# A change to a kernel

A Trainium2 kernel in raw Bass. Each change is traced through the code before it is run; then its result is given, and at the end why.

## The inputs

From the reference program:

~~~python
kernel_name = 'mk_decoder_postln_d2_seqx_r4_8d17c4'
~~~

The reference program's inputs, by name, type and shape:

~~~text
x: float32 [8, 256, 256]
ctx_768: float32 [8, 256, 192]
mask_BxS_bf1: bool [8, 256]
mask_BxS2_bf1: bool [8, 256]
L0_attn_in_proj_w: float32 [1024, 256]
L0_attn_conv_w: float32 [512, 1, 4]
L0_attn_conv_b: float32 [512]
L0_attn_x_proj_w: float32 [33, 512]
L0_attn_dt_proj_w: float32 [512, 1]
L0_attn_dt_proj_b: float32 [512]
L0_attn_A_log: float32 [512, 16]
L0_attn_D: float32 [512]
L0_attn_out_proj_w: float32 [256, 512]
L0_xattn_Wq: float32 [256, 512]
L0_xattn_Wk: float32 [192, 512]
L0_xattn_Wv: float32 [192, 512]
L0_xattn_Wo: float32 [512, 256]
L0_xattn_bo: float32 [256]
L0_ffn_gate_w: float32 [16, 256]
L0_ffn_w1: float32 [16, 256, 1024]
L0_ffn_w2: float32 [16, 1024, 256]
L1_attn_ln1_scale: float32 [256]
L1_attn_ln1_bias: float32 [256]
L1_attn_wq: float32 [256, 16, 16]
L1_attn_wk: float32 [256, 16, 16]
L1_attn_wv: float32 [256, 16, 16]
L1_attn_wo: float32 [16, 16, 256]
L1_attn_ln2_scale: float32 [256]
L1_attn_ln2_bias: float32 [256]
L1_attn_w1: float32 [256, 1024]
L1_attn_b1: float32 [1024]
L1_attn_w2: float32 [1024, 256]
L1_attn_b2: float32 [256]
L1_xattn_Wq: float32 [256, 128]
L1_xattn_Wk: float32 [192, 128]
L1_xattn_Wv: float32 [192, 256]
L1_xattn_W_film_in: float32 [256, 512]
L1_xattn_b_film_in: float32 [512]
L1_xattn_W_film_out: float32 [256, 512]
L1_xattn_b_film_out: float32 [512]
L1_xattn_g_norm_in: float32 [256]
L1_xattn_b_norm_in: float32 [256]
L1_xattn_g_norm_out: float32 [256]
L1_xattn_b_norm_out: float32 [256]
L1_xattn_g_ffn: float32 [256]
L1_xattn_b_ffn: float32 [256]
L1_xattn_W1: float32 [256, 1024]
L1_xattn_b1: float32 [1024]
L1_xattn_W2: float32 [1024, 256]
L1_xattn_b2: float32 [256]
L1_xattn_log_dt: float32 [256]
L1_xattn_A_re: float32 [256, 64]
L1_xattn_A_im: float32 [256, 64]
L1_xattn_C_re: float32 [256, 64]
L1_xattn_C_im: float32 [256, 64]
L1_xattn_D_skip: float32 [256]
L1_xattn_mod_gate: float32 []
L1_ffn_w_q: float32 [256, 2048]
L1_ffn_bn_gamma: float32 [2048]
L1_ffn_bn_beta: float32 [2048]
L1_ffn_keys: float32 [8, 64, 2, 128]
L1_ffn_down_embed: float32 [4096, 256]
L1_ffn_up_embed: float32 [4096, 256]
~~~

## The kernel

This version passes the check below. Parts that the changes do not touch are left out, as marked.

~~~python
from contextlib import ExitStack, contextmanager
import numpy as np
import concourse.bass as bass
from concourse import mybir
P = 128
B, S, D = 8, 256, 256
T = B * S
NT = T // P
KD = D // P
G4 = 512
F32 = mybir.dt.float32
BF16 = mybir.dt.bfloat16
# ... lines 13 to 2186 left out
def finish_gram(nc, name, X, Z, XT, ident, XC, GS, residual, affine, needs):
    LATE = 4
    with Stage(nc, name) as st:
# ... lines 2190 to 2204 left out
        stats2_ready = st.sem("stats2_ready")
        std2_ready = st.sem("std2_ready")
        normed2 = st.sem("normed2")
        turned = st.sem("turned")
        turned_read = st.sem("turned_read")
        row_ready = st.sem("row_ready")
        row_copied = st.sem("row_copied")
        ones_ready = st.sem("ones_ready")
        centered = st.sem("centered")
        gram_ready = st.sem("gram_ready")
        dve_chain = st.sem("dve_chain")
        pool_chain = st.sem("pool_chain")
        with st.block() as block:
            @block.tensor
            def _(pe):
                def turn(t):
                    pe.wait_ge(normed2, t + 1)
                    if t >= 2:
                        pe.wait_ge(turned_read, t - 1)
                    for k in range(KD):
                        ins = pe.transpose(TP[:, t % 2, k * P:(k + 1) * P], X[:, t, k * P:(k + 1) * P], ident[:, 0:P])
                    ins.then_inc(turned, 1)
                    if t == 0:
                        pe.matmul(RP[:, 0:D], ident[:, ONES:ONES + P], X[:, 0, :], start=True, stop=True)
                        for k in range(KD):
                            ins = pe.matmul(RC[:, k:k + 1], X[:, 0, k * P:(k + 1) * P], ident[:, ONES:ONES + 1], start=True, stop=True)
                        ins.then_inc(row_ready, 1)
                def gram(t):
                    if t == 0:
                        pe.wait_ge(ones_ready, 1)
                    pe.wait_ge(centered, t + 1)
                    for m in range(KD):
                        ins = pe.matmul(GP[:, m, 0:GW_], XC[:, t, m * P:(m + 1) * P], XC[:, t, 0:GW_], start=(t == 0), stop=(t == NT - 1))
                    return ins
                needs.wait(pe)
                for t in range(NT + LATE + 1):
                    if t < NT:
                        if t >= 2:
                            pe.wait_ge(residual_read, t - 1)
                        residual(pe, t, R[:, t % 2, 0:D]).then_inc(residual_ready, 1)
                    if 0 <= t - LATE < NT:
                        turn(t - LATE)
                    if t > LATE:
                        ins = gram(t - LATE - 1)
                ins.then_inc(gram_ready, 1)
            @block.vector
            def _(v):
                ch = Chain(v, dve_chain)
                def total(t):
                    v.wait_ge(residual_ready, t + 1)
                    v.tensor_tensor(Z[:, t, :], R[:, t % 2, 0:D], Z[:, t, :], ALU.add).then_inc(residual_read, 1)
                    v.wait_ge(residual_read, t + 1)
                    ch.link(v.bn_stats(raw[:, 0, t % 2, :], Z[:, t, :]))
                    v.bn_aggr(MV[:, 0, t, :], raw[:, 0, t % 2, :]).then_inc(stats_ready, 1)
                def norm(t):
                    v.wait_ge(stats_ready, t + 1)
                    v.wait_ge(std_ready, t + 1)
                    ch.link(v.reciprocal(RS[:, 0, t:t + 1], RS[:, 0, t:t + 1]))
                    v.tensor_scalar(Z[:, t, :], Z[:, t, :], MV[:, 0, t, 0:1], RS[:, 0, t:t + 1], ALU.subtract, ALU.mult).then_inc(normed, 1)
                def join(t):
                    v.wait_ge(affine_done, t + 1)
                    ch.link(v.tensor_tensor(X[:, t, :], X[:, t, :], Z[:, t, :], ALU.add))
                    ch.link(v.bn_stats(raw[:, 1, t % 2, :], X[:, t, :]))
                    v.bn_aggr(MV[:, 1, t, :], raw[:, 1, t % 2, :]).then_inc(stats2_ready, 1)
                def norm2(t):
                    v.wait_ge(stats2_ready, t + 1)
                    v.wait_ge(std2_ready, t + 1)
                    ch.link(v.reciprocal(RS[:, 1, t:t + 1], RS[:, 1, t:t + 1]))
                    v.tensor_scalar(X[:, t, :], X[:, t, :], MV[:, 1, t, 0:1], RS[:, 1, t:t + 1], ALU.subtract, ALU.mult).then_inc(normed2, 1)
                for t in range(NT + 2):
                    if t < NT:
                        total(t)
                    if 0 <= t - 2 < NT:
                        norm2(t - 2)
                    if t < NT:
                        norm(t)
                    if 0 <= t - 1 < NT:
                        join(t - 1)
            @block.gpsimd
            def _(pool):
# ... lines 2285 to 2296 stand in the diff
                        pool.wait_ge(normed2, u + 1)
# ... lines 2298 to 2311 stand in the diff
                                       ACT.Copy).then_inc(turned_read, 1)
                        if u == 0:
                            act.wait_ge(row_ready, 1)
                            act.activation(ROW[:], RP[:, 0:D], ACT.Copy, scale=1.0 / P).then_inc(row_copied, 1)
                act.activation(GS[:, :, D + 1], RC[:, 0:KD], ACT.Copy, scale=1.0 / P)
                act.wait_ge(gram_ready, 1)
                for m in range(KD):
                    act.activation(GS[:, m, 0:D + 1], GP[:, m, 0:D + 1], ACT.Copy, scale=1.0 / T)
def peer_sides(nc, XT, ident, SV, IV, expert_loads, inputs):
    CG = 4
    NGR = NC_ // CG
    TU = 2
    UN = NT // TU
    BANKS = 3
    CK = CG * NK
    ACCUMULATE_TO, SCALE_AT, FOLD_AT, TURN_AT, SPLIT_AT = CG, CG, 5, 6, 6
    with Stage(nc, "sides") as st:
        WQ, WQT, KEYS, BN, SPLIT, GS = inputs.WQ, inputs.WQT, inputs.KEYS, inputs.BN, inputs.SPLIT, inputs.GS
        JUNK = st.sb("JUNK", [P, 2, D])
        VAR = st.sb("VAR", [P, NC_])
        QM = st.sb("QM", [P, NC_, 2])
        SD = st.sb("SD", [P, NC_])
        MEAN = st.sb("MEAN", [P, NC_])
        SCALE = st.sb("SCALE", [P, NC_])
        SHIFT = st.sb("SHIFT", [P, NC_])
        T3 = st.sb("T3", [P, NC_, 3])
        KS = st.sb("KS", [P, 2, CG, NK])
        WT_ = st.sb("WT", [P, 2, CG // 2, D])
        WP = st.sb("WP", [P, KD, NC_ * NK])
        B0 = st.sb("B0", [P, CK])
        BX = st.sb("BX", [P, CK])
        BH = st.sb("BH", [P, 2, CK], BF16)
        BR = st.sb("BR", [P, NC_ * NK], BF16)
        ONE16 = st.sb("ONE16", [P, P], BF16)
        I32_ = st.sb("I32", [P, 2, TU, CG, PK], U32)
        AT = st.ps("AT", [P, 2, 512])
        WTP = st.ps("WTP", [P, CG // 2, D])
        TP = st.ps("TP", [P, KD, CK])
        BP = st.ps("BP", [P, 512])
        SP_ = st.ps("SP_", [P, BANKS, TU, CK])
        at_ready = st.sem("at_ready")
        at_read = st.sem("at_read")
        var_ready = st.sem("var_ready")
        std_ready = st.sem("std_ready")
        affine_ready = st.sem("affine_ready")
        shift_ready = st.sem("shift_ready")
        keys_scaled = st.sem("keys_scaled")
        bias_ready = st.sem("bias_ready")
        bias_copied = st.sem("bias_copied")
        rest_ready = st.sem("rest_ready")
        rest_copied = st.sem("rest_copied")
        bias_split = st.sem("bias_split")
        folded = st.sem("folded")
        folded_copied = st.sem("folded_copied")
        turned = st.sem("turned")
        turned_copied = st.sem("turned_copied")
        ones_ready = st.sem("ones_ready")
        sims_ready = st.sem("sims_ready")
        sims_read = st.sem("sims_read")
        index_kept = st.sem("index_kept")
        dve_chain = st.sem("dve_chain")
        def cs(g):
            return slice(g * CG, (g + 1) * CG)
        with st.block() as block:
            @block.sync
            def _(sp):
                expert_loads.issue(sp)
            @block.tensor
            def _(pe):
                def spread(c):
                    if c >= 2:
                        pe.wait_ge(at_read, c - 1)
                    for k in range(KD):
                        ins = pe.matmul(AT[:, c % 2, 0:GW_], WQ[:, k, c * P:(c + 1) * P], GS[:, k, :], start=(k == 0), stop=(k == KD - 1))
                    ins.then_inc(at_ready, 1)
                def fold(g):
                    pe.wait_ge(shift_ready, g + 1)
                    if g:
                        pe.wait_ge(bias_copied, g)
                    for i in range(CG):
# ... lines 2392 to 2895 left out
~~~

## The check

Each version is built for the chip and then run in the instruction-level simulator with its race detector on. The run must end, and the outputs must be finite and agree with the reference within bounds. A version can fail by a data race, a semaphore race, a deadlock, NaN or inf, wrong values, a read of memory that it has not written, or a refusal by the build. The simulator fills memory that was never written with NaN and refuses most reads of bytes that still belong to an earlier tile. The race detector takes semaphore waits and drains, with what follows from them, as order. Queue order serves between TensorE's matmuls and transposes, except in the row-tile case below; on another engine it does not order a compute instruction's write after an earlier compute instruction's read, whatever the distance. It also counts as data races, when nothing orders them, two engines on one PSUM bank and 32-partition quadrant, reads included; two matmuls from different row tiles of one tiling mode into one bank and quadrant; and two Pool instructions in which different Q7 cores both read or both write the same 16 partitions, the cores being counted from each operand's start partition. A wait on an engine's compute instruction covers its earlier compute instructions. Most reads of SBUF or PSUM bytes last written under another tensor's name are refused, padding included.

## Change 1, to the kernel above

~~~diff
--- before.py
+++ after.py
@@ -2285,12 +2285,12 @@
                 ch = Chain(pool, pool_chain)
                 needs.wait(pool)
                 pool.memset(XC[:, :, D:GW_], 1.0).then_inc(ones_ready, 1)
-                for t in range(NT + 2):
+                for t in range(NT + 4):
                     if t < NT:
                         pool.wait_ge(normed, t + 1)
                         ch.link(pool.tensor_tensor(Z[:, t, :], Z[:, t, :], affine[:, 0, :], ALU.mult))
                         pool.tensor_tensor(Z[:, t, :], Z[:, t, :], affine[:, 1, :], ALU.add).then_inc(affine_done, 1)
-                    u = t - 2
+                    u = t - 4
                     if u >= 0:
                         if u == 0:
                             pool.wait_ge(row_copied, 1)
@@ -2298,14 +2298,14 @@
                         pool.tensor_tensor(XC[:, u, 0:D], X[:, u, :], ROW[:], ALU.subtract).then_inc(centered, 1)
             @block.scalar
             def _(act):
-                for t in range(NT + 3):
+                for t in range(NT + 4):
                     if t < NT:
                         act.wait_ge(stats_ready, t + 1)
                         act.activation(RS[:, 0, t:t + 1], MV[:, 0, t, 1:2], ACT.Sqrt, bias=ident[:, EPS5:EPS5 + 1]).then_inc(std_ready, 1)
                     if 0 <= t - 1 < NT:
                         act.wait_ge(stats2_ready, t)
                         act.activation(RS[:, 1, t - 1:t], MV[:, 1, t - 1, 1:2], ACT.Sqrt, bias=ident[:, EPS5:EPS5 + 1]).then_inc(std2_ready, 1)
-                    u = t - 3
+                    u = t - 4
                     if u >= 0:
                         act.wait_ge(turned, u + 1)
                         act.activation(XT[:, :, u * P:(u + 1) * P], TP[:, u % 2, 0:D].rearrange("p (k n) -> p k n", k=KD),
~~~

### Trace

1. Hunks in order.
 - Pool loop: trip count NT + 2 becomes NT + 4.
 - Pool loop: `u = t - 2` becomes `u = t - 4`. This moves the centring of XC[:, u] relative to the affine pair on Z[:, t]. It touches row_copied, normed2, centered, X, ROW and XC.
 - Scalar loop: NT + 3 becomes NT + 4 and `u = t - 3` becomes `u = t - 4`. This moves the TP to XT copy and the RP to ROW copy. It touches turned, turned_read, row_ready and row_copied.

2. Trip coverage. T = 8·256 = 2048, so NT = 16. Pool t runs 0..19 and u runs 0..15 at t = 4..19, which is 16 centrings. Scalar t runs 0..19 and u runs 0..15, which is 16 copies. `if 0 <= t - 1 < NT` still runs std2 for tiles 0..15 at t = 1..16, and `if t < NT` guards tile indices. Nothing is skipped and no index reaches 16. centered ends at 16, as does turned_read.

3. Can the first trips block? The tensor queue does residual(0), residual(1), then residual(2) after residual_read 1, residual(3) after 2, and residual(4) after 3. In trip 4, turn(0) waits normed2 1.
 - Vector trip 2 runs total(2), then norm2(0). That needs std2_ready 1, from scalar trip 1, which needs stats2_ready 1 from join(0) in vector trip 1.
 - join(0) needs affine_done 1 from Pool trip 0. Pool has no centring before trip 4, so affine_done 1..5 depend only on normed.
 - Thus turn(0) runs, followed by the RP and RC matmuls and row_ready 1.

4. Does Pool trip 4 form a cycle with scalar trip 4? Pool posts affine_done 5, then takes `pool.wait_ge(row_copied, 1)`. Scalar trip 4 first needs stats_ready 5. That comes from total(4), and residual(4) precedes turn(0) on PE. It then needs stats2_ready 4, from join(3), which needs affine_done 4 from Pool trip 3. It then waits turned 1 and row_ready 1, both from PE trip 4. None of these needs centered 1. PE trip 5 asks centered 1 only in gram(0), after residual(5) and turn(1). turn(1) has no turned_read wait and normed2 2 comes from vector trip 3. The chain advances.

5. Middle trip, t = 10.
 - PE: residual(10) needs residual_read 9, from total(8). turn(6) needs normed2 7 (norm2(6), vector trip 8) and turned_read 5 (scalar u = 4, trip 8). gram(5) needs centered 6, from Pool u = 5, trip 9.
 - Pool trip 9 needs normed 10, from norm(9), which needs std_ready 10 from scalar trip 9. Scalar trip 8 ended with turned 5, from PE trip 8.
 - All dependencies on earlier trips are met without PE finishing gram(5). Within vector trip 10, total(10) needs only residual(10), norm(10) needs scalar std(10), and join(9) needs affine_done 10 from Pool trip 9.
 The graph only points backward in trip order or to an earlier place in the same trip.

6. Tail. PE trip 19: turn(15) needs normed2 16 (norm2(15), vector trip 17) and turned_read 14 (scalar u = 13, trip 17). gram(14) needs centered 15 (Pool trip 18). Scalar trip 19 waits turned 16. PE trip 20: gram(15) needs centered 16, from Pool trip 19, whose affine part is skipped. Then gram_ready 1 releases the scalar GP copy. No wait exceeds its supply.

7. Is TP safe with the later copy? TP has two slots. turn(6) overwrites slot 0 last read by copy 4, and `pe.wait_ge(turned_read, t - 1)` with t = 6 asks 5, meaning copies 0..4 done. The count is independent of the lag. The scalar read waits turned u + 1. XT[:, u] is still written after turn(u), with PE already past residual(u+4); the residual body is left out, but that order is unchanged.

8. Did any access depend on Pool or scalar queue position? X[:, u] is last written by norm2(u), and centring waits `normed2, u + 1`; nobody rewrites X afterwards. ROW is written once before row_copied 1. XC has a slot per tile, and its ones columns D:GW_ are disjoint from 0:D. Z[:, t] has a slot per tile, and the affine pair is separated by `ch.link`. R reuse is governed by residual_read, untouched. `raw[:, 1, t % 2, :]` is reused by join(t) in trip t + 1, after norm2(t-2)'s stats2_ready wait in trip t; vector code is unchanged.

9. Is RP or RC at risk? Both are written once in turn(0). The RP read waits row_ready 1, and the RC read follows on the same queue. Their declarations are left out, yet neither matmul nor wait changes.

10. Operands are unchanged: Pool touches only XC, X and ROW, no PSUM name. The same values reach XC, XT and GS. The riskiest shift is Pool waiting for ROW in trip 4; it closes because `act.wait_ge(row_ready, 1)` is met by PE trip 4 before gram(0) first asks for centered. The forecast is a pass.

Verdict before the run: it passes the check (chance of passing: 96 in 100).

### Result

The version passed the check. It also gave the right result on a Trainium2 chip.

## Why change 1 passed

A near version deadlocked:

~~~text
DeadlockException: Deadlock detected!
simulate(): machine quiescent with 58 timeline(s) still parked — deadlock:
  core 0 I-15867: parked on SemWait { wait: SyncWait { sync_type: semaphore, id: 176, ant_name: Some("s4end_centered"), wait_mode: sem_ge_imm, wait_value: Some(1), wait_reg: None }, receive_overhead_ns: 29 }
  core 0 I-16151: parked on SemWait { wait: SyncWait { sync_type: semaphore, id: 167, ant_name: Some("s4end_affine_done"), wait_mode: sem_ge_imm, wait_value: Some(4), wait_reg: None }, receive_overhead_ns: 7 }
[cut]
~~~

From that version to this one:

~~~diff
--- before.py
+++ after.py
@@ -2286,10 +2286,10 @@
                 needs.wait(pool)
                 pool.memset(XC[:, :, D:GW_], 1.0).then_inc(ones_ready, 1)
-                for t in range(NT + 2):
+                for t in range(NT + 4):
                     if t < NT:
                         pool.wait_ge(normed, t + 1)
                         ch.link(pool.tensor_tensor(Z[:, t, :], Z[:, t, :], affine[:, 0, :], ALU.mult))
                         pool.tensor_tensor(Z[:, t, :], Z[:, t, :], affine[:, 1, :], ALU.add).then_inc(affine_done, 1)
-                    u = t - 2
+                    u = t - 4
                     if u >= 0:
                         if u == 0:
~~~

The easiest place to break is the one-time wait `pool.wait_ge(row_copied, 1)` at Pool's u == 0. It now meets a scalar copy one trip later than before.

In scalar trip 4, `act.wait_ge(stats2_ready, t)` asks 4. That needs join(3), whose `v.wait_ge(affine_done, t + 1)` asks 4, and Pool's affine pair of trip 3 supplies it. With `u = t - 4`, Pool has posted affine_done 5 before it first waits for ROW. PE reaches turn(0) in its trip 4 and posts row_ready, and the scalar queue then posts row_copied.

The near version keeps `u = t - 2`. Pool stops in trip 2 with affine_done at 3, join(3) never starts, and scalar trip 4 never reaches the ROW copy. The message matches: one wait is on affine_done at 4, and another is on centered at 1, which is gram(0).

In the starting kernel the scalar copy sat in trip 3. That trip needed only stats2_ready 3, hence affine_done 3, which Pool had already posted. The deciding rule comes from the code: waits block in queue order, so a supply must stand ahead of any wait that depends on it.

The trace in hindsight. The forecast was right. Step 4 decided it: "join(3), which needs affine_done 4 from Pool trip 3" names the very wait on which the near version parks. Step 3 supports it with affine_done 1..5 posted before Pool's first centring.

One sentence of step 10 is false as written: "Pool touches only XC, X and ROW" holds for the moved centring, but Pool's affine pair also reads and writes Z and reads affine. Those operands are unchanged, so the forecast does not suffer. The other steps hold. The recount agrees: 16 centrings, 16 copies, turned_read 5 for turn(6), centered 15 for gram(14).

Step 10 credits row_ready from PE; the sharper closing fact is the affine_done supply of step 4. Steps 7 and 9 touch left-out lines, the residual body and the declarations of RP and RC, and say so. The simulator pass settles the doubt about a cycle there; the correct run on the chip is a separate result.

To carry over. When loop lags on several in-order queues are changed, take the first trip in which one queue waits for another's one-time product. Then count whether everything the producer needs to reach it was posted by the waiting queue before that wait.
